# A change to a kernel

A Trainium2 kernel in raw Bass. Each change is traced through the code before it is run; then its result is given, and at the end why.

## The inputs

From the reference program:

~~~python
kernel_name = 'mk_macaron_d1_jaxref_r8_39ad1c'
~~~

The reference program's inputs, by name, type and shape:

~~~text
L0_attn_x: float32 [2, 1024, 128]
L0_attn_Wq: float32 [128, 128]
L0_attn_Wk: float32 [128, 128]
L0_attn_Wv: float32 [128, 128]
L0_attn_Wb: float32 [128, 4]
L0_attn_qc_w: float32 [128, 4]
L0_attn_kc_w: float32 [128, 4]
L0_attn_vc_w: float32 [128, 4]
L0_attn_fir_s: float32 [4, 32, 3]
L0_attn_fir_l: float32 [4, 32, 31]
L0_attn_gW1: float32 [640, 64]
L0_attn_gb1: float32 [64]
L0_attn_gW2: float32 [64, 4]
L0_attn_gb2: float32 [4]
L0_attn_temp: float32 [4]
L0_attn_eps_floor: float32 [4, 4]
L0_attn_onorm_w: float32 [32]
L0_attn_Wo: float32 [128, 128]
L0_ffn_gate_w: float32 [128, 8]
L0_ffn_gate_b: float32 [8]
L0_ffn_w1: float32 [8, 128, 512]
L0_ffn_b1: float32 [8, 512]
L0_ffn_w2: float32 [8, 512, 128]
L0_ffn_b2: float32 [8, 128]
~~~

## The kernel

This version passes the check below. Parts that the changes do not touch are left out, as marked.

~~~python
from contextlib import ExitStack
import concourse.bass as bass
from concourse import mybir
F32 = mybir.dt.float32
I32 = mybir.dt.int32
ALU = mybir.AluOpType
ACT = mybir.ActivationFunctionType
AX = mybir.AxisListType
P = 128
BANK = 512
LN_EPS = 1e-5
class Steps:
    def __init__(self, sem):
        self.sem, self.n = sem, 0
class Chain:
    def __init__(self, eng, steps):
        self.eng, self.steps, self.sem = eng, steps, steps.sem
# ... lines 18 to 26 left out
    def step(self, ins):
        self.link(ins)
        self.wait()
def moe_ffn(nc, rep, cst, mem, banks, NT, NE, F, lead=None):
# ... lines 31 to 37 left out
    X, xr, b1T, b2bc, a = mem["X"], mem["xr"], mem["b1T"], mem["b2bc"], mem["a"]
    XNT = mem["XNT"]
# ... lines 40 to 42 left out
    NB = 4
    ident, before, ones, gw, gb = cst["ident"], cst["before"], cst["ones"], cst["gw"], cst["gb"]
    with ExitStack() as ctx:
        def sb(name, shape, dt=F32):
            return ctx.enter_context(nc.sbuf_tensor(f"{name}_{rep}", shape, dt))
        sems = []
        def sem(name):
            sems.append(nc.alloc_semaphore(name=f"{name}_{rep}"))
            return sems[-1]
# ... lines 52 to 105 left out
        mv = mem["mv"]
        def tiles(c):
            return slice(c * CT, (c + 1) * CT)
# ... lines 109 to 166 left out
                def turn(c):
                    for t in range(c * CT, (c + 1) * CT):
                        pe.wait_ge(xn_ready, t + 1)
                        if t % CT == 0 and c >= 2:
                            pe.wait_ge(xnT_ready, c - 1)
                        tr = pe.transpose(pT[c % 2][:, t % CT * P:(t % CT + 1) * P], xr[:, t, 0:D], ident[:])
                    tr.then_inc(xnT_psum, 1)
                def logits(c):
                    pe.wait_ge(xnT_ready, c + 1)
                    if c >= 2:
                        pe.wait_ge(shifted, c - 1)
                    for t in range(c * CT, (c + 1) * CT):
                        mm = pe.matmul(pGate[c % 2][:, t % CT * NE:(t % CT + 1) * NE], XNT[:, t * P:(t + 1) * P], gw[:], start=True, stop=True)
                    mm.then_inc(gate_done, 1)
# ... lines 181 to 253 left out
                def exp(c):
                    act.wait_ge(shifted, c + 1)
                    act.activation(ex[:, tiles(c), :], lg[:, tiles(c), :], ACT.Exp).then_inc(exp_done, 1)
# ... lines 257 to 412 left out
def moments(ve, X, mem, ch, first, end, arrived=None):
    stats, mv = mem["stats"], mem["mv"]
    for n in range(first, end):
        if arrived is not None and n % 4 == 0:
            ve.wait_ge(arrived[n // 4], 16)
        bs = ve.bn_stats(stats[:, n, :], X[:, n, :])
    ch.step(bs)
    for n in range(first, end):
        ag = ve.bn_aggr(mv[:, n, :], stats[:, n, :])
    ch.step(ag)
def attn_project(nc, cst, mem, banks, B, L, NH, done):
    NT, NG, TB = B * L // P, B * L // BANK, 4
    DK = P // NH
    X, XN, XNT = mem["X"], mem["XN"], mem["XNT"]
    QT, KT, KBT, K, KB, V, VB, VP = (mem[n] for n in ("QT", "KT", "KBT", "K", "KB", "V", "VB", "VP"))
    ident = cst["ident"]
    TAPS, PAD, SHIFT = cst["convw"].shape[2], VP.shape[2] - L, 32
    with ExitStack() as ctx:
        def sb(name, shape, dt=F32):
            return ctx.enter_context(nc.sbuf_tensor(f"a_{name}", shape, dt))
        def sem(name):
            return ctx.enter_context(nc.semaphore(f"a_{name}"))
        vare, rstd = sb("vare", [P, NT]), sb("rstd", [P, NT])
        PRE = [sb(f"PRE{w}", [P, B, TAPS - 1 + L]) for w in range(2)]
        CV = [sb(f"CV{w}", [P, B, L]) for w in range(2)]
        Q = sb("Q", [P, NT, P])
        KR = sb("KR", [P, NT, P])
        SQ = [mem["FS"][:].rearrange("p b l -> p (b l)").rearrange("p (t c) -> p t c", c=P), XN]
# ... lines 441 to 592 left out
                ve.tensor_scalar(vare[:], mem["mv"][:, :, 1], LN_EPS, None, ALU.add).then_inc(var_ready, 1)
# ... lines 594 to 596 left out
                    ve.tensor_scalar(XN[:, n, :], X[:, n, :], mem["mv"][:, n, 0:1], rstd[:, n:n + 1],
                                     ALU.subtract, ALU.mult).then_inc(xn_ready, 1)
# ... lines 599 to 637 left out
def attn_delta(nc, cst, mem, banks, B, L, NH):
    C = 32
    NT, TB, DK = B * L // P, 4, P // NH
    CT = P // C
    TH = NT // B
    NG = NT // TB
    QT, KT, KBT, K, KB, V, VB, VP = (mem[n] for n in ("QT", "KT", "KBT", "K", "KB", "V", "VB", "VP"))
    FS, FL, FLt, DEL = (mem[n] for n in ("FS", "FL", "FLt", "DEL"))
    FIRT = cst["firT"]
    PAD = VP.shape[2] - L
# ... lines 648 to 651 left out
    CB = P // 4
    with ExitStack() as ctx:
        def sb(name, shape, dt=F32):
            return ctx.enter_context(nc.sbuf_tensor(f"d_{name}", shape, dt))
        def sem(name):
            return ctx.enter_context(nc.semaphore(f"d_{name}"))
        ATP = sb("ATP", [P, NG, BANK])
        TP = sb("TP", [P, NG, BANK])
        TMP = sb("TMP", [P, 2, BANK])
        TT = sb("TT", [P, 2, BANK])
        BD = sb("BD", [P, 4, TB * NH, P])
# ... lines 663 to 669 stand in the diff
        bd_zero, sb_zero = sem("bd_zero"), sem("sb_zero")
        at_psum, at_ready = sem("at_psum"), sem("at_ready")
        t_ready = sem("t_ready")
# ... lines 673 to 677 left out
        ut_psum, ut_ready = sem("ut_psum"), sem("ut_ready")
# ... lines 679 to 684 left out
        o_psum = sem("o_psum")
# ... lines 686 to 692 stand in the diff
        def blocks(ap):
            return ap.rearrange("p (s n) -> p s n", n=C)
        def all_blocks(ap):
            return blocks(ap).unsqueeze(2).to_broadcast([P, TB * NH, CT, C])
        def product(pe, bank, lhs, slot):
            for t in range(TB):
                for a in range(NH):
                    mm = pe.matmul(bank[a * C:(a + 1) * C, t * P:(t + 1) * P], lhs(t, a), BD[:, slot, t * NH + a, :], start=True, stop=True)
# ... lines 701 to 703 left out
        with nc.Block() as block:
            @block.tensor
            def _(pe):
                for g in range(NG):
                    if g >= 2:
                        pe.wait_ge(at_ready, g - 1)
                    for t in range(TB):
                        for c in range(CT):
                            for h in range(NH):
                                rows, cols = slice(h * DK, (h + 1) * DK), slice((g * TB + t) * P + c * C, (g * TB + t) * P + (c + 1) * C)
                                mm = pe.matmul(banks[6 + g % 2][h * C:(h + 1) * C, t * P + c * C:t * P + (c + 1) * C],
                                               KT[rows, cols], KBT[rows, cols], start=True, stop=True)
                    mm.then_inc(at_psum, 1)
                def transposes(i):
# ... lines 718 to 720 left out
                    for t in range(TB):
                        tr = pe.transpose(banks[2 + i % 2][:, t * P:(t + 1) * P], TP[:, i % NG, t * P:(t + 1) * P], cst["ident"][:])
# ... lines 723 to 848 left out
            def _(act):
# ... lines 850 to 853 left out
                for i in range(STEPS):
# ... lines 855 to 863 left out
                    act.activation(TT[:, i % 2, :], banks[2 + i % 2][:], ACT.Copy).then_inc(tt_ready, 1)
                    if (i + 1) * CH % CB == 0:
                        j = i * CH // CB
                        act.wait_ge(fir_psum, j + 1)
                        act.activation(FLt[:, :, j * CB:(j + 1) * CB], banks[6 + j % 2][:].rearrange("p (c n) -> p n c", n=NT),
                                       ACT.Copy).then_inc(fir_taken, 1)
                for g in range(NG):
# ... lines 871 to 876 left out
                    for a in range(CT):
                        cp = act.activation(spread_dst(g % 2, a), blocks(banks[2 + i % 2][a * C:(a + 1) * C, :]), ACT.Copy)
# ... lines 879 to 886 stand in the diff
                for g in range(NG + 1):
                    if g < NG:
# ... lines 889 to 891 left out
                        act.activation(OI[:, g % 2, :], banks[g][:], ACT.Copy).then_inc(oi_taken, 1)
                    if g > 0:
                        act.wait_ge(o_psum, g)
                        act.activation(DEL[:, (g - 1) * TB:g * TB, :], banks[3 + g][:].rearrange("p (t c) -> p t c", c=P), ACT.Copy)
            @block.gpsimd
            def _(gp):
# ... lines 898 to 903 stand in the diff
                    for b in range(B):
                        lag = f.shape[1] - 1 - k
                        src, coef = line(VP[:, b, PAD - lag:PAD - lag + L]), f[:, k:k + 1].unsqueeze(2).to_broadcast([P, L // P, P])
                        if n > 0:
                            gp.wait_ge(short_fir, n)
                        gp.tensor_tensor(line(FS[:, b, :]) if k == 0 else TAP[:], src, coef, ALU.mult).then_inc(short_fir, 1)
                        n += 1
                        if k > 0:
                            gp.wait_ge(short_fir, n)
                            gp.tensor_tensor(line(FS[:, b, :]), line(FS[:, b, :]), TAP[:], ALU.add).then_inc(short_fir, 1)
# ... lines 914 to 917 left out
            def _(ve):
# ... lines 919 to 929 left out
                def add(i):
# ... lines 931 to 933 left out
                for i in range(STEPS):
# ... lines 935 to 938 left out
                    ve.tensor_tensor(BD[:, 2 + i % 2, :, :].rearrange("p s (a n) -> p s a n", n=C), all_blocks(banks[i % 2][:]), mask, ALU.mult).then_inc(z_ready, 1)
# ... lines 940 to 947 left out
                def mask_scores(g):
                    if g == NG - 1:
                        ve.wait_ge(tt_psum, STEPS + NG)
                    for h in range(NH):
                        n = g * NH + h
# ... lines 953 to 958 stand in the diff
                    ve.wait_ge(ut_psum, g + 1)
# ... lines 960 to 965 stand in the diff
                ve.wait_ge(u0_ready, NG)
                def subtract(b, n):
                    c, tile = n % CT, b * TH + n // CT
                    rows = slice(c * C, (c + 1) * C)
                    ve.wait_ge(ws_psum, n * B + b + 1)
                    ve.tensor_tensor(U[rows, tile, :], U[rows, tile, :], banks[b][rows, 0:P], ALU.subtract).then_inc(u_ready, 1)
# ... lines 972 to 996 stand in the diff
            return ctx.enter_context(nc.sbuf_tensor(f"m_{name}", shape, dt))
        def sem(name):
# ... lines 999 to 1041 stand in the diff
                            pe.wait_ge(tr_taken, i - 1)
# ... lines 1043 to 1144 stand in the diff
                    for hp in range(NP):
                        i = c * NP + hp
                        act.wait_ge(gate_psum, i + 1)
                        act.activation(G[:, c % 2, hp, :], banks[4 + i % 4][:], ACT.Gelu, bias=cst["gb1"][:, 0:1]).then_inc(gelu_ready, 1)
                def exp(c):
# ... lines 1150 to 1159 stand in the diff
                def output(c):
# ... lines 1161 to 1191 stand in the diff
                mix_square(3)
                root(2)
# ... lines 1194 to 1196 left out
            def h3(ap):
                return ap.rearrange("p t (h d) -> p (t h) d", h=NH)
            def weight(c, br):
# ... lines 1200 to 1233 stand in the diff
                def logits(c):
                    l = lg[:, tiles(c), :, :].rearrange("p t h b -> p (t h) b")
                    m = mx[:, tiles(c), :].rearrange("p t h -> p (t h)")
                    ve.wait_ge(logit_psum, c + 1)
                    ve.tensor_tensor(l, banks[3][:, 0:TB * NH * NB].rearrange("p (r b) -> p r b", b=NB),
                                     cst["gb2"][:].unsqueeze(1).to_broadcast(flat), ALU.add).then_inc(logit_read, 1)
                    ve.wait_ge(logit_read, c + 1)
                    ch.step(ve.tensor_tensor(lg[:, tiles(c), :, :], lg[:, tiles(c), :, :],
                                             cst["rtemp"][:].unsqueeze(1).unsqueeze(3).to_broadcast([P, TB, NH, NB]), ALU.mult))
                    ch.step(ve.tensor_reduce(m, l, AX.X, ALU.max))
                    ve.tensor_tensor(l, l, by_row(m), ALU.subtract).then_inc(shifted, 1)
                def weights(c):
                    e = ex[:, tiles(c), :, :].rearrange("p t h b -> p (t h) b")
                    m = mx[:, tiles(c), :].rearrange("p t h -> p (t h)")
                    ve.wait_ge(exp_done, c + 1)
                    ch.step(ve.tensor_reduce(m, e, AX.X, ALU.add))
                    fl = lg[:, tiles(c), :, :]
                    ch.step(ve.tensor_tensor(fl, cst["floor"][:].unsqueeze(1).to_broadcast([P, TB, NH, NB]),
                                             mx[:, tiles(c), :].unsqueeze(3).to_broadcast([P, TB, NH, NB]), ALU.mult))
# ... lines 1253 to 1269 stand in the diff
                    ch.step(ve.tensor_reduce(o, h3(SQM[:, c % 2, :, :]), AX.X, ALU.add))
# ... lines 1271 to 1306 stand in the diff
                ve.wait_ge(x_added, 3)
                moments(ve, X, mem, ch, NT // 2, NT - TB)
                add_x(NG - 1)
def attn_consts(nc, stack, cst, a, banks, NH, bias_ready):
    C, DK, NB, NP = 32, P // NH, 4, NH // 2
    HID = P
    U_ = a["L0_attn_gW1"].shape[1]
    def sb(name, shape, dt=F32):
        return stack.enter_context(nc.sbuf_tensor(f"c_{name}", shape, dt))
# ... lines 1316 to 1322 stand in the diff
    SPAN = cst["firT"].shape[2]
    firp = sb("firp", [P, SPAN])
# ... lines 1325 to 1330 left out
    zeroed, loaded, step, masks, ps = sem("zeroed"), sem("loaded"), sem("step"), sem("masks"), sem("ps")
    wbr = cst["wbr"]
    NLOAD = [0]
    def load(sp):
        def ld(dst, src):
            sp.dma_start(dst, src).then_inc(loaded, 16)
# ... lines 1337 to 1356 left out
        for h in range(NH):
            rows, cols = slice(h * DK, (h + 1) * DK), slice(h % 2 * U_, (h % 2 + 1) * U_)
# ... lines 1359 to 1361 left out
    def make_masks(gp):
        n = [0]
        def sel_(dst, src, op, base, pattern, cm, last=False):
            gp.wait_ge(step, n[0])
            gp.affine_select(out=dst, in_=src, compare_op=op, fill=0.0, base=base, pattern=pattern,
                             channel_multiplier=cm).then_inc(step, 1)
            n[0] += 1
# ... lines 1369 to 1371 left out
        gp.memset(sel[:], 0.0).then_inc(step, 1)
# ... lines 1373 to 1379 stand in the diff
            ms_ = gp.memset(cst["quarter"][:, i, :].rearrange("p (b s) -> p b s", s=s)[:, :, 0:s // 2], 1.0)
# ... lines 1381 to 1388 stand in the diff
        sel_(cst["mmask"][:], cst["blk"][:], ALU.is_ge, 0, [[1, P]], -1)
        v = full[:, 0, :].rearrange("p (b c) -> p b c", c=2)[:, :, 1]
        sel_(v, v, ALU.is_equal, 0, [[-2, P // 2]], 1)
        for i in range(4):
            s = 4 << i
            v = cst["quarter"][:, i, :].rearrange("p (b s) -> p b s", s=s)[:, :, 0:s // 2]
# ... lines 1395 to 1400 stand in the diff
        gp.wait_ge(slide_ready, 1)
        for k in (1, 3):
            cp = gp.tensor_copy(slide[:, k * SPAN + 1:(k + 1) * SPAN + 1], cst["ident"][0:SPAN, 0:SPAN])
# ... lines 1404 to 1409 left out
    def taps(pe, first, end):
        pe.wait_ge(bias_ready, 3)
        if first == 0:
            pe.wait_ge(slide_ready, 2)
            pe.wait_ge(fir_in, 16)
            pe.transpose(banks[6][0:SPAN, 0:P], firp[:], cst["ident"][:]).then_inc(firp_psum, 1)
            pe.wait_ge(firp_taken, 1)
        for q in range(first, end):
            if q >= 2:
                pe.wait_ge(tap_taken, q - 1)
            for k in range(4):
                t = 4 * q + k
                mm = pe.matmul(banks[6 + q % 2][:, k * P:(k + 1) * P], slide[:, SPAN - 1 - t:5 * SPAN - 1 - t], firt[:], start=True, stop=True)
# ... lines 1423 to 1434 left out
    def finish(ve):
        ch = Chain(ve, cst["dve_steps"])
# ... lines 1437 to 1445 left out
        ve.tensor_scalar(cst["wo"][:], cst["wo"][:], onrep[:, 0:1], None, ALU.mult)
    def products(pe):
        pe.wait_ge(masks, 1)
        pe.wait_ge(loaded, NLOAD[0])
        for i in range(2):
            mm = pe.matmul(banks[2 + i][:], cst["blk"][:], wm[:].rearrange("p b n u -> p (b n u)")[:, i * BANK:(i + 1) * BANK], start=True, stop=True)
        mm.then_inc(ps, 1)
# ... lines 1453 to 1459 stand in the diff
        for k in range(4):
            tr = pe.transpose(banks[1][:, k * P:(k + 1) * P], wvs[:, k, :], cst["ident"][:])
        tr.then_inc(ps, 1)
        taps(pe, 3, SPAN // 4)
    def take_products(act):
        act.wait_ge(ps, 2)
        for k in range(4):
# ... lines 1467 to 1473 stand in the diff
    return load, zero, make_masks, make_slide, products, take_products, finish, clear_taps, load_taps, taps, take_taps
def program(nc, a):
    x, out = a["L0_attn_x"], a["out"]
    B, L, D = x.shape
    NT = B * L // P
    NE, _, F = a["L0_ffn_w1"].shape
    FC = F // P
    MAXT = NT + NE - 1
    NH = a["L0_attn_Wb"].shape[1]
    with ExitStack() as ctx:
        def sb(name, shape, dt=F32):
            return ctx.enter_context(nc.sbuf_tensor(name, shape, dt))
        def sem(name):
            return ctx.enter_context(nc.semaphore(name))
        banks = [ctx.enter_context(nc.psum_tensor(f"bank{i}", [P, BANK], F32)) for i in range(8)]
        WIDE, CAP = 2 * D + 2, NT * P + P
        xr = sb("xr", [P, NT, WIDE])
        X = xr[:, :, D + 2:WIDE]
        XN = xr[:, :, 0:D]
        XNT = sb("XNT", [P, NT * P])
        b1T = sb("b1T", [P, NE, FC])
        b2bc = sb("b2bc", [P, NE, D])
        cst = {
            "dve_steps": Steps(sem("dve_step")),
            "ident": sb("ident", [P, P]), "before": sb("before", [P, P]), "ones": sb("ones", [P, P]),
# ... lines 1499 to 1502 left out
            "wqkv": sb("wqkv", [P, 3, P]), "wvk": sb("wvk", [P, 4, P]), "convw": sb("convw", [P, 3, 4]), "wb": sb("wb", [P, NH]),
# ... lines 1504 to 1515 stand in the diff
        pad_stored = sem("pad_stored")
        mem["pad_stored"], mem["numbered"], mem["bias_ready"] = pad_stored, sem("numbered"), sem("bias_ready")
        start = ctx.enter_context(ExitStack())
        b2rows = start.enter_context(nc.sbuf_tensor("b2rows", [NE, D], F32))
# ... lines 1520 to 1524 left out
        def load_x(sp):
            for c in range(4):
                sp.dma_start(X[:, 4 * c:4 * c + 4, :], x.rearrange("b (n p) d -> p (b n) d", p=P)[:, 4 * c:4 * c + 4, :]).then_inc(x_in[c], 16)
# ... lines 1528 to 1567 left out
        with ExitStack() as attn:
            PAD = 32
            def ab(name, shape):
                mem[name] = attn.enter_context(nc.sbuf_tensor(name, shape, F32))
# ... lines 1572 to 1576 left out
            with ExitStack() as delta:
                def db(name, shape):
                    mem[name] = delta.enter_context(nc.sbuf_tensor(name, shape, F32))
# ... lines 1580 to 1605 left out
~~~

## The check

Each version is built for the chip and then run in the instruction-level simulator with its race detector on. The run must end, and the outputs must be finite and agree with the reference within bounds. A version can fail by a data race, a semaphore race, a deadlock, NaN or inf, wrong values, a read of memory that it has not written, or a refusal by the build. The simulator fills memory that was never written with NaN and refuses most reads of bytes that still belong to an earlier tile.

## Change 1, to the kernel above

~~~diff
--- before.py
+++ after.py
@@ -663,7 +663,6 @@
         OI = TMP
         WT = KBT
         UT = TMP
-        VSQ = BD[:, 0, :, :]
         U = mem["XN"]
         SB = TT[:, 0, 0:B * P].rearrange("p (b c) -> p b c", c=P)
         TAP = U[:, 0:L // P, :]
@@ -686,7 +685,6 @@
         short_fir = sem("short_fir")
         fir_psum, fir_taken = sem("fir_psum"), sem("fir_taken")
         fl_psum, fl_taken = sem("fl_psum"), sem("fl_taken")
-        vsq_ready = sem("vsq_ready")
         def spread_dst(slot, a):
             return BD[a * C:(a + 1) * C, slot, :, a * C:(a + 1) * C]
         M = [BD[:, 2, :, :], BD[:, 3, :, :]] + [m[:].rearrange("p g (s c) -> p (g s) c", c=P) for m in (ATP, TP)]
@@ -879,8 +877,6 @@
                     cp.then_inc(bd_ready, 1)
                     act.wait_ge(wt_psum, g + 1)
                     act.activation(WT[:, g * BANK:(g + 1) * BANK], banks[7][:], ACT.Copy).then_inc(wt_ready, 1)
-                act.wait_ge(ut_psum, NG)
-                act.activation(VSQ, V[:], ACT.Square).then_inc(vsq_ready, 1)
                 for g in range(NG):
                     act.wait_ge(fl_psum, g + 1)
                     act.activation(FL[:, g * BANK // L, g * BANK % L:g * BANK % L + BANK], banks[5 + g % 2 * 2][:], ACT.Copy).then_inc(fl_taken, 1)
@@ -898,6 +894,7 @@
                 gp.memset(BD[:, 0:2, :, :].rearrange("p s m c -> p (s m c)"), 0.0).then_inc(bd_zero, 1)
                 def line(ap):
                     return ap.rearrange("p (t c) -> p t c", c=P)
+                gp.wait_ge(t_ready, NG)
                 f = cst["firs"]
                 n = 0
                 for k in range(f.shape[1]):
@@ -953,6 +950,10 @@
                         ve.wait_ge(m_psum, n + 1)
                         ve.tensor_tensor(M[g].rearrange("p (t h) c -> p t h c", h=NH)[:, :, h, :], banks[4 + n % 2][:].rearrange("p (t c) -> p t c", c=P),
                                          cst["mmask"][:].unsqueeze(1).to_broadcast([P, TB, P]), ALU.mult).then_inc(m_ready, 1)
+                def largest(g):
+                    part = slice(g * TB, (g + 1) * TB)
+                    for br, src in ((3, V), (1, FLt)):
+                        ve.tensor_reduce(mem["ST"][:, part, br, :], src[:, part, :].rearrange("p t (h d) -> p t h d", h=NH), AX.X, ALU.max)
                 ve.wait_ge(tz_psum, STEPS)
                 for g in range(NG):
                     mask_scores(g)
@@ -960,6 +961,9 @@
                     if g >= 2:
                         ve.wait_ge(u0_psum, g - 1)
                     ve.tensor_copy(UT[:, g % 2, :], banks[6][:]).then_inc(ut_ready, 1)
+                    if g == 0:
+                        ve.wait_ge(fir_taken, P // CB)
+                    largest(g)
                     if g > 0:
                         take_u0(g - 1)
                 take_u0(NG - 1)
@@ -972,25 +976,18 @@
                 def state(b, n):
                     ve.wait_ge(s_psum, n * B + b + 1)
                     ve.tensor_tensor(SB[:, b, :], banks[2 + b][:, 0:P], cst["blk"][:], ALU.mult).then_inc(s_ready, 1)
-                def v_stats(c):
-                    part = slice(c * TB, (c + 1) * TB)
-                    ve.tensor_reduce(mem["ST"][:, part, 1, 3, :], V[:, part, :].rearrange("p t (h d) -> p t h d", h=NH), AX.X, ALU.max)
-                    ve.tensor_reduce(mem["ms"][:, part, 3, :], VSQ[:, part, :].rearrange("p t (h d) -> p t h d", h=NH), AX.X, ALU.add)
                 for n in range(STEPS_S):
                     subtract(0, n)
                     subtract(1, n)
                     state(0, n)
                     state(1, n)
-                    if n % 8 == 7:
-                        if n == 7:
-                            ve.wait_ge(vsq_ready, 1)
-                        v_stats(n // 8)
 def attn_mix(nc, cst, mem, banks, B, L, NH):
     NT, NG, TB, DK = B * L // P, B * L // BANK, 4, P // NH
     NB, NP = 4, NH // 2
     X, XNT, V, VP, FS, FL, FLt, DEL = (mem[n] for n in ("X", "XNT", "V", "VP", "FS", "FL", "FLt", "DEL"))
+    ST = mem["ST"]
     PAD = VP.shape[2] - L
-    R = 2 * NB * NH
+    R, LOW = NB * NH, 32
     ident = cst["ident"]
     with ExitStack() as ctx:
         def sb(name, shape, dt=F32):
@@ -999,43 +996,48 @@
             return ctx.enter_context(nc.semaphore(f"m_{name}"))
         FSt = sb("FSt", [P, NT, P])
         DELT = sb("DELT", [P, NT * P])
-        SQ = sb("SQ", [P, 2, 2, TB, P])
-        DSQ = sb("DSQ", [P, 2, TB, P])
-        SQM = sb("SQM", [P, 2, TB, P])
-        ST, ms = mem["ST"], mem["ms"]
-        STT = sb("STT", [R, NT * P])
+        SQ = sb("SQ", [P, 2, NB, BANK])
+        STT = sb("STT", [LOW + R, NT * P])
         G = sb("G", [P, 2, NP, BANK])
         lg = sb("lg", [P, NT, NH, NB])
         mx = sb("mx", [P, NT, NH])
         ex = sb("ex", [P, NT, NH, NB])
-        MIX = sb("MIX", [P, NT, P])
-        TMP = sb("TMP", [P, TB, P])
-        PM, PV = sb("PM", [P, 2, TB, P]), sb("PV", [P, 2, TB, P])
+        PW = sb("PW", [P, 2, NB, TB, P])
+        SQM = sb("SQM", [P, 2, TB, P])
+        MIX = sb("MIX", [P, 2, TB, P])
         os_ = sb("os", [P, NT, NH])
         ro = sb("ro", [P, NT, NH])
         OT = sb("OT", [P, 2, BANK])
         tr_psum, tr_taken = sem("tr_psum"), sem("tr_taken")
-        sq_ready, sq_read = sem("sq_ready"), sem("sq_read")
-        dsq_ready, dsq_read = sem("dsq_ready"), sem("dsq_read")
-        ms_ready, rms_ready = sem("ms_ready"), sem("rms_ready")
-        st_psum, st_taken = sem("st_psum"), sem("st_taken")
+        sq_early, sq_late = sem("sq_early"), sem("sq_late")
+        rows_clear = sem("rows_clear")
+        rms_psum, rms_taken, rms_ready = sem("rms_psum"), sem("rms_taken"), sem("rms_ready")
+        max_ready, max_psum, max_taken = sem("max_ready"), sem("max_psum"), sem("max_taken")
         gate_psum, gelu_ready = sem("gate_psum"), sem("gelu_ready")
         logit_psum, logit_read = sem("logit_psum"), sem("logit_read")
         shifted, exp_done = sem("shifted"), sem("exp_done")
-        weights_ready, pool_mix = sem("weights_ready"), sem("pool_mix")
-        mix_ready, mixsq_ready, os_ready, ro_ready = sem("mix_ready"), sem("mixsq_ready"), sem("os_ready"), sem("ro_ready")
+        weighted = sem("weighted")
+        mix_psum, mixsq_ready, os_ready, ro_ready = sem("mix_psum"), sem("mixsq_ready"), sem("os_ready"), sem("ro_ready")
         o_ready = sem("o_ready")
         oT_psum, oT_taken = sem("oT_psum"), sem("oT_taken")
         out_psum, x_added = sem("out_psum"), sem("x_added")
         tok = [FSt, FLt, DEL, V]
+        MAXES = (2, 4, 7, 8)
         def half(hp):
             return slice(hp * P // NP, (hp + 1) * P // NP)
         def tiles(c):
             return slice(c * TB, (c + 1) * TB)
+        def part(c):
+            return slice(c * BANK, (c + 1) * BANK)
+        def branch(c, br):
+            b, o = c * BANK // L, c * BANK % L
+            return (FS[:, b, o:o + BANK], FL[:, b, o:o + BANK], DELT[:, part(c)], VP[:, b, PAD + o:PAD + o + BANK])[br]
+        def rms_bank(c):
+            return banks[2 + c % 2]
         with nc.Block() as block:
             @block.tensor
             def _(pe):
-                def branches(c):
+                def turn_branches(c):
                     for k in range(2):
                         i = c * 2 + k
                         if i >= 2:
@@ -1043,102 +1045,134 @@
                         for t in range(TB):
                             n = c * TB + t
                             src = DEL[:, n, :] if k == 1 else FS[:, n * P // L, n * P % L:n * P % L + P]
-                            tr = pe.transpose(banks[i % 2][:, t * P:(t + 1) * P], src, ident[:])
+                            tr = pe.transpose(banks[k][:, t * P:(t + 1) * P], src, ident[:])
                         tr.then_inc(tr_psum, 1)
-                def stats(c):
-                    pe.wait_ge(rms_ready, c + 1)
-                    if c > 0:
-                        pe.wait_ge(st_taken, c)
-                    for t in range(TB):
-                        tr = pe.transpose(banks[2][0:R, t * P:(t + 1) * P], ST[:, c * TB + t, :, :, :].rearrange("p k b h -> p (k b h)"), ident[:])
-                    tr.then_inc(st_psum, 1)
                 def gate_bank(c, hp):
                     return banks[4 + (c * NP + hp) % 4]
-                def branch(c, br, hp):
-                    b, o = c * BANK // L, c * BANK % L
-                    return (FS[half(hp), b, o:o + BANK], FL[half(hp), b, o:o + BANK], DELT[half(hp), c * BANK:(c + 1) * BANK],
-                            VP[half(hp), b, PAD + o:PAD + o + BANK])[br]
                 def gate_early(c):
                     if c >= 2:
                         pe.wait_ge(gelu_ready, (c - 1) * NP)
                     for hp in range(NP):
-                        pe.matmul(gate_bank(c, hp)[:], cst["w1x"][:], XNT[:, c * BANK:(c + 1) * BANK], start=True, stop=False)
+                        pe.matmul(gate_bank(c, hp)[:], cst["w1x"][:], XNT[:, part(c)], start=True, stop=False)
                     for br in (0, 1, 3):
                         for hp in range(NP):
-                            pe.matmul(gate_bank(c, hp)[:], cst["wbr"][half(hp), br, hp, :], branch(c, br, hp), start=False, stop=False)
+                            pe.matmul(gate_bank(c, hp)[:], cst["wbr"][half(hp), br, hp, :], branch(c, br)[half(hp)], start=False, stop=False)
+                def squares(c):
+                    if c >= 2:
+                        pe.wait_ge(rms_taken, c - 1)
+                    if c == 3:
+                        pe.wait_ge(logit_read, 2)
+                    pe.wait_ge(sq_early, 2 * (c + 1))
+                    pe.wait_ge(sq_late, 2 * (c + 1))
+                    for k, br in enumerate((1, 3, 0, 2)):
+                        mm = pe.matmul(rms_bank(c)[LOW:LOW + R, :], cst["selr"][:, br, :], SQ[:, c % 2, br, :], start=(k == 0), stop=(k == NB - 1))
+                    mm.then_inc(rms_psum, 1)
+                def turn_max(c):
+                    pe.wait_ge(max_ready, MAXES[c])
+                    if c > 0:
+                        pe.wait_ge(max_taken, c)
+                    for t in range(TB):
+                        tr = pe.transpose(banks[2][0:R, t * P:(t + 1) * P], ST[:, c * TB + t, :, :].rearrange("p b h -> p (b h)"), ident[:])
+                    tr.then_inc(max_psum, 1)
                 def gate_late(c):
                     pe.wait_ge(tr_taken, 2 * c + 2)
                     for hp in range(NP):
-                        pe.matmul(gate_bank(c, hp)[:], cst["wbr"][half(hp), 2, hp, :], branch(c, 2, hp), start=False, stop=False)
-                    pe.wait_ge(st_taken, c + 1)
+                        pe.matmul(gate_bank(c, hp)[:], cst["wbr"][half(hp), 2, hp, :], branch(c, 2)[half(hp)], start=False, stop=False)
+                    pe.wait_ge(rms_ready, c + 1)
+                    pe.wait_ge(max_taken, c + 1)
                     for hp in range(NP):
-                        pe.matmul(gate_bank(c, hp)[:], cst["wst"][:, hp, :], STT[:, c * BANK:(c + 1) * BANK], start=False, stop=True).then_inc(gate_psum, 1)
+                        pe.matmul(gate_bank(c, hp)[:], cst["wst"][:, hp, :], STT[:, part(c)], start=False, stop=True).then_inc(gate_psum, 1)
                 def logits(c):
                     pe.wait_ge(gelu_ready, (c + 1) * NP)
                     if c >= 1:
                         pe.wait_ge(logit_read, c)
+                    if c == 0:
+                        pe.wait_ge(rms_taken, 2)
+                    if c == 2:
+                        pe.wait_ge(rms_taken, NG)
                     for t in range(TB):
                         for hp in range(NP):
                             o = t * NH * NB + hp * 2 * NB
                             mm = pe.matmul(banks[3][:, o:o + 2 * NB], G[:, c % 2, hp, t * P:(t + 1) * P], cst["w2bd"][:], start=True, stop=True)
                     mm.then_inc(logit_psum, 1)
+                def add_branches(c):
+                    if c < 2:
+                        pe.wait_ge(tr_taken, 2 * NG)
+                    else:
+                        pe.wait_ge(o_ready, c - 1)
+                    for br in range(NB):
+                        pe.wait_ge(weighted, c * NB + br + 1)
+                        mm = pe.matmul(banks[c % 2][:], ident[:], PW[:, c % 2, br, :, :].rearrange("p t c -> p (t c)"),
+                                       start=(br == 0), stop=(br == NB - 1))
+                    mm.then_inc(mix_psum, 1)
                 def turn(c):
                     pe.wait_ge(o_ready, c + 1)
-                    pe.wait_ge(tr_taken, 2 * NG)
-                    if c > 0:
+                    if c == 0:
+                        pe.wait_ge(rms_taken, NG)
+                        pe.wait_ge(max_taken, NG)
+                    else:
                         pe.wait_ge(oT_taken, c)
                     for t in range(TB):
-                        tr = pe.transpose(banks[1][:, t * P:(t + 1) * P], MIX[:, c * TB + t, :], ident[:])
+                        tr = pe.transpose(banks[2][:, t * P:(t + 1) * P], MIX[:, c % 2, t, :], ident[:])
                     tr.then_inc(oT_psum, 1)
                 def project(c):
                     pe.wait_ge(oT_taken, c + 1)
-                    if c > 0:
-                        pe.wait_ge(x_added, c)
+                    pe.wait_ge(gelu_ready, NG * NP)
                     for t in range(TB):
-                        mm = pe.matmul(banks[0][:, t * P:(t + 1) * P], OT[:, c % 2, t * P:(t + 1) * P], cst["wo"][:], start=True, stop=True)
+                        mm = pe.matmul(banks[4 + c][:, t * P:(t + 1) * P], OT[:, c % 2, t * P:(t + 1) * P], cst["wo"][:], start=True, stop=True)
                     mm.then_inc(out_psum, 1)
-                branches(0)
+                turn_branches(0)
                 gate_early(0)
-                branches(1)
+                turn_branches(1)
                 gate_early(1)
-                branches(2)
-                stats(0)
+                squares(0)
+                turn_max(0)
+                squares(1)
+                turn_max(1)
+                turn_branches(2)
                 gate_late(0)
-                branches(3)
-                stats(1)
                 gate_late(1)
+                turn_branches(3)
                 logits(0)
                 gate_early(2)
                 logits(1)
                 gate_early(3)
-                stats(2)
+                squares(2)
+                turn_max(2)
+                squares(3)
+                turn_max(3)
+                add_branches(0)
                 gate_late(2)
-                stats(3)
                 gate_late(3)
+                add_branches(1)
                 logits(2)
                 logits(3)
-                for c in range(NG):
+                for c in range(2):
+                    turn(c)
+                    project(c)
+                for c in range(2, NG):
+                    add_branches(c)
+                for c in range(2, NG):
                     turn(c)
                     project(c)
             @block.scalar
             def _(act):
                 def branches(c):
-                    if c >= 2:
-                        act.wait_ge(sq_read, (c - 2) * 2 + 2)
-                    act.activation(SQ[:, c % 2, 1, :, :], FLt[:, tiles(c), :], ACT.Square).then_inc(sq_ready, 1)
                     act.wait_ge(tr_psum, c * 2 + 1)
                     act.activation(FSt[:, tiles(c), :].rearrange("p t c -> p (t c)"), banks[0][:], ACT.Copy).then_inc(tr_taken, 1)
-                    act.wait_ge(tr_taken, c * 2 + 1)
-                    act.activation(SQ[:, c % 2, 0, :, :], FSt[:, tiles(c), :], ACT.Square).then_inc(sq_ready, 1)
+                    if c >= 2:
+                        act.wait_ge(rms_psum, c - 1)
+                    act.activation(SQ[:, c % 2, 0, :], branch(c, 0), ACT.Square).then_inc(sq_late, 1)
                     act.wait_ge(tr_psum, c * 2 + 2)
-                    act.activation(DELT[:, c * BANK:(c + 1) * BANK], banks[1][:], ACT.Copy).then_inc(tr_taken, 1)
+                    act.activation(SQ[:, c % 2, 2, :], banks[1][:], ACT.Square).then_inc(sq_late, 1)
+                    act.activation(DELT[:, part(c)], banks[1][:], ACT.Copy).then_inc(tr_taken, 1)
                 def roots(c):
-                    act.wait_ge(ms_ready, c + 1)
-                    act.activation(ST[:, tiles(c), 0, :, :].rearrange("p t b h -> p t (b h)"), ms[:, tiles(c), :, :].rearrange("p t b h -> p t (b h)"),
-                                   ACT.Sqrt).then_inc(rms_ready, 1)
+                    act.wait_ge(rms_psum, c + 1)
+                    act.activation(STT[LOW:LOW + R, part(c)], rms_bank(c)[LOW:LOW + R, :], ACT.Sqrt, scale=1.0 / DK).then_inc(rms_taken, 1)
                 def rows(c):
-                    act.wait_ge(st_psum, c + 1)
-                    act.activation(STT[:, c * BANK:(c + 1) * BANK], banks[2][0:R, :], ACT.Copy).then_inc(st_taken, 1)
+                    act.wait_ge(max_psum, c + 1)
+                    act.wait_ge(rows_clear, 1)
+                    act.activation(STT[0:R, part(c)], banks[2][0:R, :], ACT.Copy).then_inc(max_taken, 1)
                 def gelu(c):
                     if c >= 2:
                         act.wait_ge(logit_psum, c - 1)
@@ -1150,10 +1184,10 @@
                     act.wait_ge(shifted, c + 1)
                     act.activation(ex[:, tiles(c), :, :], lg[:, tiles(c), :, :], ACT.Exp).then_inc(exp_done, 1)
                 def mix_square(c):
-                    act.wait_ge(mix_ready, c + 1)
+                    act.wait_ge(mix_psum, c + 1)
                     if c >= 2:
                         act.wait_ge(os_ready, c - 1)
-                    act.activation(SQM[:, c % 2, :, :], MIX[:, tiles(c), :], ACT.Square).then_inc(mixsq_ready, 1)
+                    act.activation(SQM[:, c % 2, :, :].rearrange("p t c -> p (t c)"), banks[c % 2][:], ACT.Square).then_inc(mixsq_ready, 1)
                 def root(c):
                     act.wait_ge(os_ready, c + 1)
                     act.activation(ro[:, tiles(c), :], os_[:, tiles(c), :], ACT.Sqrt).then_inc(ro_ready, 1)
@@ -1161,31 +1195,31 @@
                     act.wait_ge(oT_psum, c + 1)
                     if c >= 2:
                         act.wait_ge(out_psum, c - 1)
-                    act.activation(OT[:, c % 2, :], banks[1][:], ACT.Copy).then_inc(oT_taken, 1)
+                    act.activation(OT[:, c % 2, :], banks[2][:], ACT.Copy).then_inc(oT_taken, 1)
                 branches(0)
                 branches(1)
                 roots(0)
-                branches(2)
                 rows(0)
                 roots(1)
-                branches(3)
                 rows(1)
                 gelu(0)
                 gelu(1)
-                roots(2)
-                roots(3)
-                rows(2)
-                rows(3)
+                branches(2)
                 exp(0)
                 exp(1)
+                branches(3)
+                roots(2)
+                rows(2)
+                roots(3)
+                rows(3)
                 gelu(2)
                 gelu(3)
                 mix_square(0)
                 mix_square(1)
+                exp(2)
+                exp(3)
                 root(0)
                 root(1)
-                exp(2)
-                exp(3)
                 output(0)
                 output(1)
                 mix_square(2)
@@ -1200,34 +1234,28 @@
                 return ex[:, tiles(c), :, :].rearrange("p t h b -> p (t h) b")[:, :, br:br + 1].to_broadcast([P, TB * NH, DK])
             @block.gpsimd
             def _(gp):
+                gp.memset(STT[0:LOW, :], 0.0).then_inc(rows_clear, 1)
+                gp.wait_ge(rows_clear, 1)
                 for c in range(NG):
                     if c >= 2:
-                        gp.wait_ge(dsq_read, c - 1)
-                    gp.tensor_tensor(DSQ[:, c % 2, :, :], DEL[:, tiles(c), :], DEL[:, tiles(c), :], ALU.mult).then_inc(dsq_ready, 1)
-                for c in range(NG):
-                    gp.wait_ge(weights_ready, c + 1)
-                    pm, pv = PM[:, c % 2, :, :], PV[:, c % 2, :, :]
-                    if c >= 2:
-                        gp.wait_ge(mix_ready, c - 1)
-                    gp.tensor_tensor(h3(pm), h3(DEL[:, tiles(c), :]), weight(c, 2), ALU.mult).then_inc(pool_mix, 1)
-                    gp.tensor_tensor(h3(pv), h3(V[:, tiles(c), :]), weight(c, 3), ALU.mult).then_inc(pool_mix, 1)
+                        gp.wait_ge(rms_psum, c - 1)
+                        gp.wait_ge(rms_ready, 2)
+                    for br in (1, 3):
+                        gp.tensor_tensor(SQ[:, c % 2, br, :], branch(c, br), branch(c, br), ALU.mult).then_inc(sq_early, 1)
+                    if c % 2 == 1:
+                        gp.wait_ge(sq_early, 2 * (c + 1))
+                        for k in range(c - 1, c + 1):
+                            gp.wait_ge(rms_taken, k + 1)
+                            if k > 0:
+                                gp.wait_ge(rms_ready, k)
+                            gp.tensor_scalar(STT[LOW:LOW + R, part(k)], STT[LOW:LOW + R, part(k)], 1e-4, None, ALU.max).then_inc(rms_ready, 1)
             @block.vector
             def _(ve):
                 ch = Chain(ve, cst["dve_steps"])
-                def stats(c):
-                    ve.tensor_reduce(ST[:, tiles(c), 1, 2, :], DEL[:, tiles(c), :].rearrange("p t (h d) -> p t h d", h=NH), AX.X, ALU.max)
-                    ve.wait_ge(dsq_ready, c + 1)
-                    ve.tensor_reduce(ms[:, tiles(c), 2, :], DSQ[:, c % 2, :, :].rearrange("p t (h d) -> p t h d", h=NH), AX.X, ALU.add).then_inc(dsq_read, 1)
-                    for k, br in enumerate((1, 0)):
-                        if br == 0:
-                            ve.wait_ge(tr_taken, c * 2 + 1)
-                        ve.tensor_reduce(ST[:, tiles(c), 1, br, :], tok[br][:, tiles(c), :].rearrange("p t (h d) -> p t h d", h=NH), AX.X, ALU.max)
-                        ve.wait_ge(sq_ready, c * 2 + k + 1)
-                        ve.tensor_reduce(ms[:, tiles(c), br, :], SQ[:, c % 2, br, :, :].rearrange("p t (h d) -> p t h d", h=NH), AX.X, ALU.add).then_inc(sq_read, 1)
-                    ve.wait_ge(dsq_read, c + 1)
-                    ve.wait_ge(sq_read, (c + 1) * 2)
-                    m = ms[:, tiles(c), :, :].rearrange("p t b h -> p (t b h)")
-                    ve.tensor_scalar(m, m, 1.0 / DK, 1e-8, ALU.mult, ALU.max).then_inc(ms_ready, 1)
+                def largest(c, br):
+                    if br == 0:
+                        ve.wait_ge(tr_taken, 2 * c + 1)
+                    ve.tensor_reduce(ST[:, tiles(c), br, :], tok[br][:, tiles(c), :].rearrange("p t (h d) -> p t h d", h=NH), AX.X, ALU.max).then_inc(max_ready, 1)
                 flat = [P, TB * NH, NB]
                 def by_row(ap):
                     return ap.unsqueeze(2).to_broadcast(flat)
@@ -1253,17 +1281,12 @@
                     ch.step(ve.tensor_tensor(e, e, fl.rearrange("p t h b -> p (t h) b"), ALU.max))
                     ch.step(ve.tensor_reduce(m, e, AX.X, ALU.add))
                     ch.step(ve.reciprocal(m, m))
-                    ve.tensor_tensor(e, e, by_row(m), ALU.mult).then_inc(weights_ready, 1)
-                def mix(c):
-                    ve.wait_ge(weights_ready, c + 1)
-                    M = MIX[:, tiles(c), :]
-                    ve.tensor_tensor(h3(M), h3(FSt[:, tiles(c), :]), weight(c, 0), ALU.mult)
-                    ch.step(ve.tensor_tensor(h3(TMP[:]), h3(FLt[:, tiles(c), :]), weight(c, 1), ALU.mult))
-                    ch.step(ve.tensor_tensor(M, M, TMP[:], ALU.add))
-                    ve.wait_ge(pool_mix, 2 * c + 1)
-                    ch.step(ve.tensor_tensor(M, M, PM[:, c % 2, :, :], ALU.add))
-                    ve.wait_ge(pool_mix, 2 * c + 2)
-                    ve.tensor_tensor(M, M, PV[:, c % 2, :, :], ALU.add).then_inc(mix_ready, 1)
+                    ch.step(ve.tensor_tensor(e, e, by_row(m), ALU.mult))
+                def weigh(c):
+                    if c >= 2:
+                        ve.wait_ge(mix_psum, c - 1)
+                    for br in range(NB):
+                        ve.tensor_tensor(h3(PW[:, c % 2, br, :, :]), h3(tok[br][:, tiles(c), :]), weight(c, br), ALU.mult).then_inc(weighted, 1)
                 def mean_square(c):
                     ve.wait_ge(mixsq_ready, c + 1)
                     o = os_[:, tiles(c), :].rearrange("p t h -> p (t h)")
@@ -1271,36 +1294,42 @@
                     ve.tensor_scalar(o, o, 1.0 / DK, 1e-5, ALU.mult, ALU.add).then_inc(os_ready, 1)
                 def normalise(c):
                     ve.wait_ge(ro_ready, c + 1)
-                    ve.wait_ge(mix_ready, c + 1)
+                    ve.wait_ge(mix_psum, c + 1)
                     o = ro[:, tiles(c), :].rearrange("p t h -> p (t h)")
                     ch.step(ve.reciprocal(o, o))
-                    M = MIX[:, tiles(c), :]
-                    ve.tensor_tensor(h3(M), h3(M), ro[:, tiles(c), :].rearrange("p t h -> p (t h)").unsqueeze(2).to_broadcast([P, TB * NH, DK]), ALU.mult).then_inc(o_ready, 1)
+                    if c >= 2:
+                        ve.wait_ge(oT_psum, c - 1)
+                    ve.tensor_tensor(h3(MIX[:, c % 2, :, :]), banks[c % 2][:].rearrange("p (r d) -> p r d", d=DK),
+                                     o.unsqueeze(2).to_broadcast([P, TB * NH, DK]), ALU.mult).then_inc(o_ready, 1)
                 def add_x(c):
                     ve.wait_ge(out_psum, c + 1)
-                    ve.tensor_tensor(X[:, tiles(c), :], X[:, tiles(c), :], banks[0][:].rearrange("p (t c) -> p t c", c=P), ALU.add).then_inc(x_added, 1)
-                for c in range(NG):
-                    stats(c)
+                    ve.tensor_tensor(X[:, tiles(c), :], X[:, tiles(c), :], banks[4 + c][:].rearrange("p (t c) -> p t c", c=P), ALU.add).then_inc(x_added, 1)
+                for c, br in ((0, 2), (0, 0), (1, 2), (1, 0), (2, 2), (3, 2)):
+                    largest(c, br)
                 logits(0)
                 logits(1)
-                for c in range(2):
-                    weights(c)
-                    mix(c)
+                largest(2, 0)
+                weights(0)
+                weigh(0)
+                largest(3, 0)
+                weights(1)
+                weigh(1)
+                logits(2)
+                logits(3)
                 mean_square(0)
                 mean_square(1)
-                logits(2)
-                logits(3)
+                weights(2)
+                weigh(2)
                 normalise(0)
                 normalise(1)
-                for c in range(2, NG):
-                    weights(c)
-                    mix(c)
+                weights(3)
+                weigh(3)
                 add_x(0)
                 add_x(1)
+                ve.wait_ge(x_added, 2)
+                moments(ve, X, mem, ch, 0, NT // 2)
                 mean_square(2)
                 mean_square(3)
-                ve.wait_ge(x_added, 2)
-                moments(ve, X, mem, ch, 0, NT // 2)
                 normalise(2)
                 normalise(3)
                 add_x(2)
@@ -1316,7 +1345,7 @@
     def sem(name):
         return stack.enter_context(nc.semaphore(f"c_{name}"))
     wm, wr, wx = (sb(n, [P, NB, NP, P]) for n in ("wm", "wr", "wx"))
-    sel = sb("sel", [P, 8, 8, NH])
+    sel = sb("sel", [P, 8, 12, NH])
     onrep = sb("onrep", [P, 1])
     full = sb("full", [P, 2, P])
     wvs = sb("wvs", [P, 4, P])
@@ -1373,7 +1402,7 @@
         n[0] += 1
         gp.wait_ge(step, 1)
         for i in range(8):
-            gp.memset(sel[:, i, i, :], 1.0)
+            gp.memset(sel[:, i, i + 8 if i < NB else i - NB, :], 1.0)
         gp.memset(full[:, 0, :].rearrange("p (b s) -> p b s", s=2)[:, :, 1], 1.0)
         for i in range(4):
             s = 4 << i
@@ -1381,8 +1410,8 @@
         ms_.then_inc(step, 1)
         n[0] += 1
         v = sel[:].rearrange("p a b h -> p (a b) h")
-        sel_(v, v, ALU.is_ge, 0, [[0, 64], [-DK, NH]], 1)
-        sel_(v, v, ALU.is_ge, DK - 1, [[0, 64], [DK, NH]], -1)
+        sel_(v, v, ALU.is_ge, 0, [[0, 96], [-DK, NH]], 1)
+        sel_(v, v, ALU.is_ge, DK - 1, [[0, 96], [DK, NH]], -1)
         v = cst["blk"][:].rearrange("p (b c) -> p b c", c=C)
         sel_(v, v, ALU.is_ge, 0, [[-C, 4], [0, C]], 1)
         sel_(v, v, ALU.is_ge, C - 1, [[C, 4], [0, C]], -1)
@@ -1395,6 +1424,7 @@
             sel_(v, v, ALU.is_ge, -s // 2, [[-s, P // s], [0, s // 2]], 1)
             sel_(v, v, ALU.is_ge, s - 1, [[s, P // s], [0, s // 2]], -1)
         gp.wait_ge(step, n[0])
+        gp.tensor_copy(cst["selr"][:].rearrange("p i (b h) -> p i b h", h=NH), sel[:, 0:NB, 8:8 + NB, :])
         gp.tensor_copy(full[:, 1, :], cst["ident"][:]).then_inc(masks, 1)
     def make_slide(gp):
         gp.memset(slide[:], 0.0).then_inc(slide_ready, 1)
@@ -1453,7 +1483,7 @@
         pe.transpose(banks[1][:, 0:P], cst["wqkv"][:, 2, :], cst["ident"][:]).then_inc(ps, 1)
         for i in range(8):
             w = (wr, wx)[i // NB]
-            mm = pe.matmul(banks[0][0:8 * NH, 0:NP * P], sel[:, i, :, :].rearrange("p b h -> p (b h)"),
+            mm = pe.matmul(banks[0][0:12 * NH, 0:NP * P], sel[:, i, :, :].rearrange("p b h -> p (b h)"),
                            w[:, i % NB, :, :].rearrange("p n u -> p (n u)"), start=(i == 0), stop=(i == 7))
         mm.then_inc(ps, 1)
         pe.wait_ge(wv_scaled, 1)
@@ -1467,7 +1497,7 @@
             sc = act.activation(wvs[:, k, :], banks[1][:, 0:P], ACT.Copy, scale=cst["convw"][:, 2, k:k + 1])
         sc.then_inc(wv_scaled, 1)
         act.wait_ge(ps, 3)
-        act.activation(cst["wst"][:].rearrange("p n u -> p (n u)"), banks[0][0:8 * NH, 0:NP * P], ACT.Copy)
+        act.activation(cst["wst"][:].rearrange("p n u -> p (n u)"), banks[0][0:12 * NH, 0:NP * P], ACT.Copy)
         act.wait_ge(ps, 4)
         act.activation(cst["wvk"][:].rearrange("p k c -> p (k c)"), banks[1][:], ACT.Copy)
         take_taps(act, 3, SPAN // 4)
@@ -1504,12 +1534,11 @@
             "firs": sb("firs", [P, a["L0_attn_fir_s"].shape[2]]), "firT": sb("firT", [P, P, 32]),
             "w1x": sb("w1x", [P, P]), "gb1": sb("gb1", [P, 1]), "gb2": sb("gb2", [P, 4]), "rtemp": sb("rtemp", [P, NH]),
             "floor": sb("floor", [P, NH, 4]), "wo": sb("wo", [P, P]), "w2bd": sb("w2bd", [P, 8]),
-            "wbr": sb("wbr", [P, 4, 2, P]), "wst": sb("wst", [32, 2, P]),
+            "wbr": sb("wbr", [P, 4, 2, P]), "wst": sb("wst", [48, 2, P]), "selr": sb("selr", [P, 4, 4 * NH]),
         }
         xsort = nc.dram_tensor("xsort", (NE * CAP + P, WIDE), F32, kind="Internal").ap()
         xnext = nc.dram_tensor("xnext", (NT * P, D), F32, kind="Internal").ap()
-        ST, ms = sb("ST", [P, NT, 2, 4, NH]), sb("ms", [P, NT, 4, NH])
-        mem = {"ST": ST, "ms": ms, "stats": sb("stats", [P, NT, 6]), "mv": sb("mv", [P, NT, 2]), "X": X, "xr": xr, "XN": XN, "XNT": XNT, "b1T": b1T, "b2bc": b2bc, "a": a,
+        mem = {"ST": sb("ST", [P, NT, 4, NH]), "stats": sb("stats", [P, NT, 6]), "mv": sb("mv", [P, NT, 2]), "X": X, "xr": xr, "XN": XN, "XNT": XNT, "b1T": b1T, "b2bc": b2bc, "a": a,
                "xsort": xsort, "xnext": xnext}
         small_in, pool_step, consts, bias_psum = (sem(n) for n in ("small_in", "pool_step", "consts", "bias_psum"))
         x_in, x_back = ([sem(f"{n}{c}") for c in range(4)] for n in ("x_in", "x_back"))
~~~

### Trace

1. Hunks in order.
- delta: `VSQ`, `vsq_ready`, the act `ut_psum` wait and the act Square go.
- Pool gains `gp.wait_ge(t_ready, NG)` before the short FIR.
- DVE gains `largest(g)` into `ST` branches 3 and 1; `v_stats` goes.
- mix: `ms`, `DSQ`, `TMP`, `PM`, `PV` go. `SQ` is channel-major, `STT` has 48 rows, `PW` is new, `MIX` has two slots, semaphores are renamed.
- PE: `squares` (banks 2/3, rows 32:48), `turn_max` (bank 2, rows 0:16), `add_branches` (banks 0/1), `turn` (bank 2), `project` (banks 4 to 7).
- act, Pool and DVE orders are rewritten.
- consts: `sel` has 12 groups, `selr` is new, `wst` has 48 rows. program: `ST` is [P,NT,4,NH].

2. Sizes. The old `wst` has 32 = 8·NH rows, so NH=4, DK=32, R=16, LOW+R=48. Four x loads of four tiles give NT=16, NG=4, NP=2.

3. Does the removed act wait on `ut_psum` leave something open? `OI` and `UT` are both `TMP`. DVE writes `UT`, PE reads it for u0, and act writes `OI` from `banks[g]`. The waits for `OI` are in lines left out, so only the printed lines can be judged; the FL copy that now follows writes `FL` from banks 5 and 7 under `fl_psum`, not `TMP`. `vsq_ready` has no waiter left.

4. `largest(g)` in delta reads `V` and `FLt`. Each FLt copy fills columns `j*CB:(j+1)*CB` of every tile, CB=32, so all four copies are needed. `ve.wait_ge(fir_taken, P // CB)` waits 4, before the first read. Could it hang? Act's FLt copies sit in the STEPS loop, ahead of act's later loops; `ut_ready` is already issued when DVE waits. The PE placing of the last FIR product is left out; no printed line ties it to `take_u0`. `V` has no printed writer in delta.

5. The Pool wait on `t_ready`: its incrementing lines are left out. Pool has already issued the printed `bd_zero` memset. Nothing printed makes `t_ready` depend on `short_fir`. Left there.

6. Constants. For i<4, `sel[:, i, i+8]` with `wr` gives rows 32..47; for i≥4, `sel[:, i, i-4]` with `wx` gives rows 0..15. Groups 4..7 stay zero, so wst rows 16..31 are zero. The view has 8·12=96 groups, matching `[0, 96]`. Old ST order was k=0 rms with `wr`, k=1 max with `wx`; new STT has max in 0:16 and rms in 32:48. Agreement. `selr[p,i,b,h]` = sel[p,i,8+b,h] is nonzero only for i=b and p in head h. Its copy follows `gp.wait_ge(step, n[0])`. Its reader is in a later Block.

7. Values. Old: sqrt(max(ms/32, 1e-8)); new: max(sqrt(sum/32), 1e-4). Equal. Square inputs: FS, FL and VP are channel by token, and bank 1 holds DEL transposed, so the partition sum by head is right. Four matmuls accumulate, `start=(k == 0)`, each adding nonzero rows only for its own branch.

8. STT init. Does the matmul with K=48 read unwritten rows? Rows 16..31 come only from `gp.memset(STT[0:LOW, :], 0.0)`. `rows` waits `rows_clear` 1 before overwriting 0:16, and PE waits `max_taken` and `rms_ready`, both after the memset. Rows 32:48: act writes, Pool clamps after `rms_taken` k+1, PE waits `rms_ready` c+1. Closed. Operands start at partitions 0 and 32, and Pool touches SBUF only.

9. SQ slots. Pool c=2 waits `rms_psum` 1, act c=2 likewise; c=3 waits 2. squares(0) waits `sq_early` 2, `sq_late` 2; squares(3) waits 8 and 8. Each semaphore has one engine incrementing it. Pool's increments for c=0 and c=1 come without a wait between; the skill says an instruction completes when all eight cores are done and each core takes its queue in order, so the count of 2 means c=0.

10. Banks 2 and 3. Is a PE write beside an act read a collision? turn_max(0) writes bank 2 partitions 0:16 while roots(0) may read 32:48. The Trainium skill's PSUM page measures different quadrants of one bank as clean, and gives `first_mm` clearing per quadrant. turn_max(1) waits `max_taken` 1, after roots(0) on act. squares(2) waits `rms_taken` 1, and gate_late(1) has already waited `max_taken` 2. logits(0) waits `rms_taken` 2 for bank 3; squares(3) waits `logit_read` 2; logits(2) waits `rms_taken` 4. turn(0) waits `rms_taken` and `max_taken` 4. All full-height uses are ordered.

11. Banks 0 and 1. turn_branches i waits `tr_taken` i-1: bank 0 for i=2 waits 1, bank 1 for i=3 waits 2. Bank 1 is also read by the Square, whose release rides on the DELT copy behind it. ScalarE is strict FIFO on the skill page, and the later DELT copy carries the count. add_branches(0) waits 8. add_branches(2) waits `o_ready` 1; normalise(0) came after `ro_ready`, hence after mix_square(0). add_branches(3) waits 2. Both readers are covered.

12. Banks 4 to 7. project(c) writes `banks[4 + c]` after `gelu_ready` 8; each has one reader, add_x(c), under `out_psum` c+1.

13. max_ready: order (0,2),(0,0),(1,2),(1,0),(2,2),(3,2),(2,0),(3,0). MAXES 2, 4, 7, 8 match the last needed reduction per c. Branch 0 waits `tr_taken` 2c+1; the odd counts are the FSt copies.

14. Deadlock walk.
- PE reaches squares(1) after branches(0),(1) on act; roots(0), rows(0), roots(1), rows(1) then follow, and Pool clamps.
- gate_late(0),(1) feed gelu(0),(1). turn_branches(2) preceded them; act branches(2) precedes exp(0), and PE turn_branches(3) needs exactly `tr_taken` 6. Then logits(0),(1) feed DVE and exp.
- DVE largest(2,0) waits 5, satisfied. largest(3,0) waits 7, from branches(3), which follows exp(1), whose `shifted` 2 DVE issued earlier.
- squares(2), turn_max(2), squares(3), turn_max(3) meet roots(2), rows(2), roots(3), rows(3) in that order; add_branches(0) gets weigh(0).
- gate_late(2),(3), add_branches(1), then gelu and mix_square(0),(1) run. DVE logits(2),(3) precede mean_square, and exp(2),(3) precede root(0).
- turn/project 0 and 1 take normalise(0),(1). add_branches(2) needs `weighted` 12 and `o_ready` 1; weigh(3) waits `mix_psum` 2. mean_square(2) waits `mixsq_ready` 3, act after output(1). No cycle.

15. Slot reuse. PW: weigh(2) waits `mix_psum` 1. MIX: normalise(2) waits `oT_psum` 1. SQM: mix_square(2) waits `os_ready` 1. OT: output(2) waits `out_psum` 1. weigh reads `ex` after the stepped multiply. normalise reads one PSUM operand, and `ro` after `ch.step`. moments(0, 8) follows `x_added` 2.

16. Space. SQ 16 KiB, PW 16 and MIX 4 replace 30 KiB; ST and ms shrink by 2 KiB. Net growth is about 4 KiB in mix. Delta alone holds ATP, TP, TMP, TT and BD, 56 KiB, plus its own inner tensors, against about 80 KiB here; the full total cannot be formed.

17. Weighing. No printed line yields a fault. What remains open is the hidden `t_ready` and FIR ordering, and quadrant sharing in bank 2. The riskiest new access is the K=48 read of `STT`, closed by `gp.memset(STT[0:LOW, :], 0.0)` with `act.wait_ge(rows_clear, 1)`. The forecast is a pass.

Verdict before the run: it passes the check (chance of passing: 77 in 100).

### Result

The version failed with a data race.

~~~text
PsumBankConflict: PSUM bank conflict (core 0): PE WRITE(bank5) and the earlier PE WRITE(bank5) both use PSUM bank 5, partitions 0-31, and nothing orders them: the earlier instruction is PE instruction #2398 and engine PE is only synchronized with PE instructions through #2380. PSUM collision: two Tensor Engine matmuls from different row tiles (stationary operands at SBUF partitions 64 and 0, tiling mode 64x128) write the same PSUM bank quadrant (partitions 0-127 and 0-127) without ordering. The PE array runs different row tiles of one tiling mode concurrently; on trn2 this is NRT error 1004 (PSUM_COLLISION) at 4 or more fp32 columns per matmul and silently wrong sums at 1-2 columns.
Prior Instruction I-6624 :  PE Matmult out=[dt.float32@bank5_set:[[512, 128], [1, 512]]] in=[dt.float32@m_DELT_set+131072:[[2048, 64], [1, 512]], dt.float32@wbr_set+66176:[[1024, 64], [1, 128]]] start_tensor_calc=False stop_tensor_calc=False tile_size=(64, 128) tile_position=(64, 0) 
Current Instruction I-6628 :  PE Matmult out=[dt.float32@bank5_set:[[512, 128], [1, 512]]] in=[dt.float32@m_STT_set:[[2048, 48], [1, 512]], dt.float32@wst_set+128:[[256, 48], [1, 128]]] start_tensor_calc=False stop_tensor_calc=True tile_size=(64, 128) tile_position=(0, 0)  update:S[m_gate_psum]++1
~~~

## Trying a fix

The message pairs two PE writes to bank 5 in gate_late(0), hp=1. The earlier, I-6624, is the branch 2 product: half(1) puts its stationary operand `wbr` at partitions 64 to 127, tile position (64, 0). The current one, I-6628, is the `wst` product with `STT` rows 0 to 47, position (0, 0). The change raised those rows from 32 to 48, so both products now run in mode 64x128, on different row tiles that the array runs concurrently. `rms_ready` and `max_taken` order other engines' work, not I-6624; PE is synchronized only through #2380. A repair must make the `wst` product wait for the last branch product. A semaphore on it does so for every c and keeps the 48-row layout; padding to a full-height mode would need more cleared rows.

~~~diff
--- before.py
+++ after.py
@@ -1011,5 +1011,5 @@
         tr_psum, tr_taken = sem("tr_psum"), sem("tr_taken")
         sq_early, sq_late = sem("sq_early"), sem("sq_late")
-        rows_clear = sem("rows_clear")
+        rows_clear, late_psum = sem("rows_clear"), sem("late_psum")
         rms_psum, rms_taken, rms_ready = sem("rms_psum"), sem("rms_taken"), sem("rms_ready")
         max_ready, max_psum, max_taken = sem("max_ready"), sem("max_psum"), sem("max_taken")
@@ -1078,7 +1078,9 @@
                     pe.wait_ge(tr_taken, 2 * c + 2)
                     for hp in range(NP):
-                        pe.matmul(gate_bank(c, hp)[:], cst["wbr"][half(hp), 2, hp, :], branch(c, 2)[half(hp)], start=False, stop=False)
+                        mm = pe.matmul(gate_bank(c, hp)[:], cst["wbr"][half(hp), 2, hp, :], branch(c, 2)[half(hp)], start=False, stop=False)
+                    mm.then_inc(late_psum, 1)
                     pe.wait_ge(rms_ready, c + 1)
                     pe.wait_ge(max_taken, c + 1)
+                    pe.wait_ge(late_psum, c + 1)
                     for hp in range(NP):
                         pe.matmul(gate_bank(c, hp)[:], cst["wst"][:, hp, :], STT[:, part(c)], start=False, stop=True).then_inc(gate_psum, 1)
~~~

The last branch 2 product, hp=1, raises `late_psum` to c + 1, and PE waits for that before either `wst` product, so every earlier write to the bank is complete. For hp=0 both operands start at partition 0. The increment precedes its wait on PE, so no cycle arises, and no memory is added. The remaining risk is a second fault in the rewritten mix, or after it, which the stop at c=0 hid; the bank and slot waits there traced clean. Chance of passing: 83 in 100.

The patched version passed the check.

The pass confirms that ordering the branch 2 products before the `wst` products removes the conflict, for every c, though it was not run on a chip. The patch cures the fault. Its wait also holds back the hp=0 `wst` product, which needed no order. "A repair must make the `wst` product wait" is too strong: the same paragraph names padding to a full-height mode as another way.

## Why change 1 failed

The rule comes from the message and from the Trainium skill's PSUM page, which measured it on silicon: two TensorE writes from different row tiles of one tiling mode into one bank and quadrant need an order, and place in one queue does not supply it. At 4 or more fp32 columns the result is error 1004. Each of these products writes 512, so on a chip the unordered pair risks that error.

In the passing kernel the same two lines met in bank 5, but `STT` had 32 rows: by the tile sizes, likely a 32-row mode, so not two tiles of one mode.

The trace in hindsight. No step asked which row tile each matmul uses. Step 8 came closest: it took the "matmul with K=48" only as a question of unwritten rows. Step 14 treated `gate_late` only as a place for deadlock, and step 12 looked at banks 4 to 7 only for `project`. None asked whether matmuls of different row tiles on one PE queue need an order.

The PSUM page cited in step 10 also says that different row tiles may not write one bank at once. Step 10 used it only for PE against act and for `first_mm` clearing.

Step 17's "No printed line yields a fault" is false: the lines of `gate_late`, with `STT` at 48 rows, show the pair. Step 17 also listed "quadrant sharing in bank 2" as open although step 10 had closed it, and it named the K=48 read as closed by the memset, which settles the bytes and leaves the bank write unexamined.

To carry over. When a change alters the row count or start partition of a matmul operand, or which matmuls share a bank, list each matmul's row tile and tiling mode per bank. Two row tiles of one mode writing the same bank quadrant need an order, and a wait on other engines' work does not give it unless the waits behind that work show the first matmul complete, by its own increment or a later matmul's, for example.
